# A change to a kernel

A Trainium2 kernel in raw Bass. Each change is traced through the code before it is run; then its result is given, and at the end why.

## The inputs

From the reference program:

~~~python
kernel_name = 'mk_adaln_d1_jaxref_r8_2db6c0'
_drawn_inputs = setup_inputs
def setup_inputs(seed: int=0):
    np.random.seed(seed)
    _w = jnp.asarray
    def _L0_attn_setup():
        import jax, jax.numpy as jnp
        import numpy as np
        BH = 32
        BW = 32
        key = jax.random.key(seed)
        k1, k2, k3, k4 = jax.random.split(key, 4)
        B, S, K, N = (2, 256, 512, 512)
        data = jax.random.normal(k1, (B, S, K), dtype=jnp.float32)
        weight = jax.random.normal(k2, (N, K), dtype=jnp.float32) * 0.02
        bias = jax.random.normal(k3, (N,), dtype=jnp.float32) * 0.02
        Nb, Kb = (N // BH, K // BW)
        block_on = jax.random.uniform(k4, (Nb, Kb)) < 0.3
        mask = jnp.repeat(jnp.repeat(block_on, BH, axis=0), BW, axis=1).astype(jnp.int32)
        return {'data': data, 'mask': mask, 'weight': weight, 'bias': bias}
    _L0_attn_in = _L0_attn_setup()
    def _L0_ffn_setup():
        import jax, jax.numpy as jnp
        import numpy as np
        DIM = 512
        HID = 1376
        R = 16
        SCALING = 32.0 / 16.0
        def _lora_linear(x, w, a, b):
            base = jnp.einsum('bsd,od->bso', x, w)
            low = jnp.einsum('bsr,or->bso', jnp.einsum('bsd,rd->bsr', x, a), b)
            return base + low * SCALING
        key = jax.random.key(seed)
        ks = jax.random.split(key, 10)
        s_in = 1.0 / np.sqrt(DIM)
        s_hid = 1.0 / np.sqrt(HID)
        return {'x': jax.random.normal(ks[0], (4, 256, DIM), jnp.float32), 'w1': jax.random.normal(ks[1], (HID, DIM), jnp.float32) * s_in, 'w3': jax.random.normal(ks[2], (HID, DIM), jnp.float32) * s_in, 'w2': jax.random.normal(ks[3], (DIM, HID), jnp.float32) * s_hid, 'lora_A1': jax.random.normal(ks[4], (R, DIM), jnp.float32) * s_in, 'lora_B1': jax.random.normal(ks[5], (HID, R), jnp.float32) * 0.02, 'lora_A3': jax.random.normal(ks[6], (R, DIM), jnp.float32) * s_in, 'lora_B3': jax.random.normal(ks[7], (HID, R), jnp.float32) * 0.02, 'lora_A2': jax.random.normal(ks[8], (R, HID), jnp.float32) * s_hid, 'lora_B2': jax.random.normal(ks[9], (DIM, R), jnp.float32) * 0.02}
    _L0_ffn_in = _L0_ffn_setup()
    _L0_c = _w((lambda *s: np.random.randn(*s).astype(np.float32) * 0.05)(2, 512))
    _L0_wmod = _w((lambda *s: np.random.randn(*s).astype(np.float32) * 0.05)(512, 6 * 512) * 512 ** (-0.5))
    _d = {'L0_attn_data': _L0_attn_in['data'], 'L0_attn_mask': _L0_attn_in['mask'], 'L0_attn_weight': _L0_attn_in['weight'], 'L0_attn_bias': _L0_attn_in['bias'], 'L0_ffn_w1': _L0_ffn_in['w1'], 'L0_ffn_w3': _L0_ffn_in['w3'], 'L0_ffn_w2': _L0_ffn_in['w2'], 'L0_ffn_lora_A1': _L0_ffn_in['lora_A1'], 'L0_ffn_lora_B1': _L0_ffn_in['lora_B1'], 'L0_ffn_lora_A3': _L0_ffn_in['lora_A3'], 'L0_ffn_lora_B3': _L0_ffn_in['lora_B3'], 'L0_ffn_lora_A2': _L0_ffn_in['lora_A2'], 'L0_ffn_lora_B2': _L0_ffn_in['lora_B2'], 'L0_c': _L0_c, 'L0_wmod': _L0_wmod}
    _x0 = _d['L0_attn_data']
    _d['L0_attn_data'] = jax.random.normal(jax.random.fold_in(jax.random.key(seed), 1), (2, 512, 512), dtype=_x0.dtype)
    del _x0
    return _d
def setup_inputs(seed=0):
    import zlib
    import numpy as np
    out = dict(_drawn_inputs(seed))
    spreads = {}
    factors = {'L0_attn_bias': 8.0}
    for name, (base, spread) in spreads.items():
        noise = np.random.default_rng([zlib.crc32(name.encode()), seed]).standard_normal(out[name].shape)
        drawn = base * np.exp(spread * noise) if base else spread * noise
        out[name] = jnp.asarray(drawn.astype(out[name].dtype))
    for name, factor in factors.items():
        out[name] = (out[name] * factor).astype(out[name].dtype)
    return out
~~~

## The kernel

This version passes the check below. Parts that the changes do not touch are left out, as marked.

~~~python
from contextlib import ExitStack
import numpy as np
import concourse.bass as bass
from concourse import mybir
P = 128
ALU = mybir.AluOpType
ACT = mybir.ActivationFunctionType
AX = mybir.AxisListType
F32 = mybir.dt.float32
F32R = mybir.dt.float32r
I32 = mybir.dt.int32
B, S, D, HID, R = 2, 512, 512, 1376, 16
BLOCK = 32
SCALING = 32.0 / 16.0
EPS = 1e-05
GATE_MIN = 0.25
KT = D // P
T = S // P
TILES = B * T
NORMS = 2 * TILES
HT = -(-HID // P)
# ... lines 22 to 31 stand in the diff
LORA_CUTS = [(LORA_B13, LORA_A13), (LORA_A13, LORA_A2), (LORA_A2, LORA_B2), (LORA_B2, LORA_COLS)]
BLOCK_ONES, KEEP_B, KEEP_A, KEEP_BIAS = 0, P, P + 1, P + 2
# ... lines 34 to 53 stand in the diff
    wmod_rows = wmod.rearrange("(k p) n -> p k n", p=P)
    with ExitStack() as ctx:
        def sb(name, shape, dt=F32, at=ctx):
            return at.enter_context(nc.sbuf_tensor(name, shape, dt))
        def sem(name):
            return ctx.enter_context(nc.semaphore(name))
        xt = sb("xt", [P, B, T, D])
        ht_hi = [sb(f"ht_hi{b}", [P, KT, S], F32R) for b in range(B)]
        ht_lo = [sb(f"ht_lo{b}", [P, KT, S], F32R) for b in range(B)]
        work = sb("work", [P, WORK, D])
        raw = sb("raw", [P, SLOTS, D])
        g = sb("g", [P, S])
        g_hi = [sb(f"g_hi{n}", [P, S], F32R) for n in range(2)]
# ... lines 67 to 78 stand in the diff
        rstd = sb("rstd", [P, NORMS])
        minus_half = sb("minus_half", [P, 1])
        def weight_tiles(js, at):
            for j in js:
                for n in range(2):
                    up_hi[n].append(sb(f"w{n}_hi{j}", [P, KT, WIDTH[j]], F32R, at))
                    up_lo[n].append(sb(f"w{n}_lo{j}", [P, KT, WIDTH[j]], F32R, at))
                down_hi.append(sb(f"w2_hi{j}", [P, D], F32R, at))
                down_lo.append(sb(f"w2_lo{j}", [P, D], F32R, at))
# ... lines 88 to 125 stand in the diff
        parts_ready = sem("parts_ready")
        mask_summed = sem("mask_summed")
        mask_out = sem("mask_out")
        block_on_ready = sem("block_on_ready")
        wa_masked = sem("wa_masked")
# ... lines 131 to 143 stand in the diff
        exponent_ready = sem("exponent_ready")
        variance_ready = sem("variance_ready")
        rstd_ready = sem("rstd_ready")
        normed = sem("normed")
        turned = sem("turned")
        h_ready = sem("h_ready")
        h_high_ready = sem("h_high_ready")
        h_low_ready = sem("h_low_ready")
        attn_out = sem("attn_out")
        attn_gated = sem("attn_gated")
        x1_ready = sem("x1_ready")
        merge_out = sem("merge_out")
        merged = sem("merged")
        w_high_ready = sem("w_high_ready")
        w_ready = sem("w_ready")
# ... lines 159 to 164 left out
        down_out = sem("down_out")
        down_gated = sem("down_gated")
# ... lines 167 to 175 stand in the diff
        def weight_parts(r):
            j, n = divmod(r, 3)
            if n < 2:
                src = raw[:, r % SLOTS, 0:KT * WIDTH[j]].rearrange("p (k n) -> p k n", k=KT)
                return src, up_hi[n][j][:], up_lo[n][j][:]
            return raw[0:WIDTH[j], r % SLOTS], down_hi[j][0:WIDTH[j]], down_lo[j][0:WIDTH[j]]
        def tile_of(i):
            return (i % TILES) // T, i % T
        block = ctx.enter_context(nc.Block())
# ... lines 185 to 197 stand in the diff
                    sp.wait_ge(w_ready, r - SLOTS + 1)
                sp.dma_start(raw[:, r % SLOTS], ffn[r]).then_inc(raw_loaded[r % SLOTS], 16)
            for n in range(TILES):
                sp.wait_ge(x2_ready, n + 1)
                sp.dma_start(out_rows[n // T, :, n % T], xt[:, n // T, n % T]).then_inc(stored, 16)
# ... lines 203 to 208 stand in the diff
                pool.wait_ge(moments_ready, i + 1)
                nc.gpsimd.tensor_scalar(var_eps[:, i:i + 1], moments[:, i, 1:2], EPS, None,
                                        ALU.add).then_inc(variance_ready, 1)
                pool.wait_ge(variance_ready, i + 1)
                nc.gpsimd.tensor_tensor(rstd[:, i:i + 1], var_eps[:, i:i + 1], minus_half[:],
                                        ALU.pow).then_inc(rstd_ready, 1)
            def low(i):
                b, t = tile_of(i)
                pool.wait_ge(h_high_ready, i + 1)
# ... lines 218 to 281 stand in the diff
                if i >= TILES:
                    act.wait_ge(attn_out, T * (b + 1))
                nc.scalar.activation(ht_hi[b][:, :, t * P:(t + 1) * P],
                                     work[:, i % WORK].rearrange("p (k s) -> p k s", k=KT),
                                     ACT.Copy).then_inc(h_high_ready, 1)
            def weight_high(r):
# ... lines 288 to 307 stand in the diff
                more = s + 2 < HT
                if more:
                    weight_high(3 * (s + 2))
# ... lines 311 to 313 left out
                nc.scalar.activation(g[0:w], up_a[0:w], ACT.Silu).then_inc(silu_ready, 1)
                if more:
                    weight_high(3 * (s + 2) + 1)
                act.wait_ge(g_ready, s + 1)
# ... lines 318 to 325 stand in the diff
                b, t = tile_of(i)
                if i < TILES:
                    dve.wait_ge(x_loaded[b], 16)
                else:
                    dve.wait_ge(x1_ready, i - TILES + 1)
                if i >= 2:
                    dve.wait_ge(moments_ready, i - 1)
                nc.vector.bn_stats(stats[:, i % 2], xt[:, b, t]).then_inc(stats_ready, 1)
                dve.wait_ge(stats_ready, i + 1)
                nc.vector.bn_aggr(moments[:, i], stats[:, i % 2]).then_inc(moments_ready, 1)
            def norm(i):
                b, t = tile_of(i)
                dve.wait_ge(rstd_ready, i + 1)
                if i >= WORK:
# ... lines 340 to 390 stand in the diff
                cols = D if r % 3 == 2 else KT * WIDTH[r // 3]
                dve.wait_ge(raw_loaded[r % SLOTS], 16 * (r // SLOTS + 1))
                dve.wait_ge(merge_out, r + 1)
                w = raw[0:rows, r % SLOTS, 0:cols]
                nc.vector.scalar_tensor_tensor(w, side[SIDE[("merge", r)] % 2][0:rows, 0:cols], SCALING, w,
                                               ALU.mult, ALU.add).then_inc(merged, 1)
            def weight_low(r):
                src, high, low = weight_parts(r)
                dve.wait_ge(w_high_ready, r + 1)
                nc.vector.tensor_tensor(low, src, f32(high), ALU.subtract).then_inc(w_ready, 1)
# ... lines 401 to 414 stand in the diff
            moment(2)
# ... lines 416 to 425 stand in the diff
            dve.wait_ge(mask_out, 1)
# ... lines 427 to 494 stand in the diff
                if s + 2 <= HT:
                    if more:
                        merge(3 * (s + 2))
                    weight_low(3 * (s + 2) - 1)
                if more:
                    merge(3 * (s + 2) + 1)
                    weight_low(3 * (s + 2))
                dve.wait_ge(silu_ready, s + 1)
                dve.wait_ge(h3_out, s + 1)
                nc.vector.tensor_tensor(g[0:w], up_b[0:w], g[0:w], ALU.mult).then_inc(g_ready, 1)
                if more:
                    merge(3 * (s + 2) + 2)
                    weight_low(3 * (s + 2) + 1)
# ... lines 508 to 520 stand in the diff
            for n in range(T, TILES):
                down_end(n)
        @block.tensor
        def _(pe):
            def free_side(job):
# ... lines 526 to 532 stand in the diff
                pe.wait_ge(normed, i + 1)
                for k in range(KT):
                    last = nc.tensor.transpose(dst[:, k * P:(k + 1) * P], work[:, i % WORK, k * P:(k + 1) * P],
# ... lines 536 to 569 stand in the diff
                w = WIDTH[j]
                dst = free_side(("merge", r))
                if n < 2:
                    rows = slice(n * RANKS, (n + 1) * RANKS)
                    for k in range(KT):
                        last = nc.tensor.matmul(dst[:, k * w:(k + 1) * w],
                                                parts[rows, LORA_A13 + k * P:LORA_A13 + (k + 1) * P],
                                                parts[rows, LORA_B13 + j * P:LORA_B13 + j * P + w],
                                                start=True, stop=True)
                else:
                    rows = slice((j % 2) * RANKS, (j % 2 + 1) * RANKS)
                    at = LORA_A2 + (j // 2) * P
                    last = nc.tensor.matmul(dst[0:w], parts[rows, at:at + w], parts[rows, LORA_B2:LORA_B2 + D],
                                            start=True, stop=True)
                last.then_inc(merge_out, 1)
            def up(s, n, dst, signal):
                b, j = divmod(s, HT)
                w = WIDTH[j]
                pe.wait_ge(w_ready, 3 * j + n + 1)
                for k in range(KT):
                    nc.tensor.matmul(dst[0:w], up_hi[n][j][:, k], ht_hi[b][:, k], start=(k == 0), stop=False)
                    nc.tensor.matmul(dst[0:w], up_hi[n][j][:, k], ht_lo[b][:, k], start=False, stop=False)
                    last = nc.tensor.matmul(dst[0:w], up_lo[n][j][:, k], ht_hi[b][:, k], start=False,
                                            stop=(k == KT - 1))
                last.then_inc(signal, 1)
            def down(s, t):
                b, j = divmod(s, HT)
                w = WIDTH[j]
# ... lines 598 to 607 stand in the diff
                last = nc.tensor.matmul(acc[t][:], lo, down_hi[j][0:w], start=False, stop=(j == HT - 1))
# ... lines 609 to 654 stand in the diff
                    pe.wait_ge(h_low_ready, NORMS)
                if more:
                    merge(3 * (s + 2))
                if s:
                    pe.wait_ge(silu_ready, s)
                up(s, 0, up_a, h1_out)
                if more:
                    merge(3 * (s + 2) + 1)
                if s:
                    pe.wait_ge(g_ready, s)
                up(s, 1, up_b, h3_out)
                if more:
                    merge(3 * (s + 2) + 2)
# ... lines 668 to 677 stand in the diff
    def by_feature(m):
        return m.reshape(KT, P, -1).transpose(1, 0, 2)
    ffn = np.zeros((3 * HT, P, D), np.float32)
    for j, w in enumerate(WIDTH):
        for n, up in enumerate((w1, w3)):
# ... lines 683 to 687 left out
    for n, (a, b) in enumerate(((a1, b1), (a3, b3))):
        rows = slice(n * RANKS, (n + 1) * RANKS)
        lora[rows, LORA_B13:LORA_B13 + HID] = stack(b.T)
        lora[rows, LORA_A13:LORA_A13 + D] = stack(a)
        lora[rows, LORA_B2:LORA_B2 + D] = stack(b2.T)
    for j, w in enumerate(WIDTH):
        at = LORA_A2 + (j // 2) * P
# ... lines 695 to 701 left out
    return {
# ... lines 703 to 705 left out
        "bias": np.tile(bias, (2, 1)),
# ... lines 707 to 730 left out
~~~

## The check

Each version is built for the chip and then run in the instruction-level simulator with its race detector on. The run must end, and the outputs must be finite and agree with the reference within bounds. A version can fail by a data race, a semaphore race, a deadlock, NaN or inf, wrong values, a read of memory that it has not written, or a refusal by the build. The simulator fills memory that was never written with NaN and refuses most reads of bytes that still belong to an earlier tile.

## Change 1, to the kernel above

~~~diff
--- before.py
+++ after.py
@@ -22,10 +22,15 @@
 WIDTH = [min(P, HID - j * P) for j in range(HT)]
 NB = D // BLOCK
 SLOTS = 5
-WORK = 3
+WORK = 4
 EARLY_TILES = 2
 RANKS = 4 * R
-SHIFT_A, SCALE_A, GATE_A, SHIFT_F, SCALE_F, GATE_F = (n * KT for n in range(6))
+SHIFT_A, SCALE_A, GATE_A, SHIFT_F, SCALE_F, GATE_F = range(6)
+QUAD = 32
+BOTH = 0
+MOD_PASSES = [[(SHIFT_A, BOTH), (SCALE_A, BOTH)],
+              [(GATE_A, 1), (GATE_A, 2), (GATE_F, 1), (GATE_F, 2)],
+              [(SHIFT_F, BOTH), (SCALE_F, BOTH)]]
 A2_COLS = -(-HT // 2) * P
 LORA_B13, LORA_A13, LORA_A2, LORA_B2 = 0, HID, HID + D, HID + D + A2_COLS
 LORA_COLS = LORA_B2 + D
@@ -34,20 +39,21 @@
 CONST_COLS = P + 3
 MERGES = [("merge", r) for r in range(3 * HT)]
 def side_jobs():
-    jobs = [("mask", 0), ("mod", 0), ("mod", 1), ("gate", 0), ("gate", 1)]
-    jobs += [("norm", i) for i in (4, 5, 6, 7)] + [("mod", 2)]
-    jobs += [("norm", 8), ("norm", 9), MERGES[0], ("norm", 10), MERGES[1], MERGES[2], ("norm", 11)]
-    jobs += MERGES[3:6]
-    for j in range(HT):
-        jobs += MERGES[3 * (j + 2):3 * (j + 3)]
-        if j < T:
-            jobs.append(("norm", NORMS - T + j))
-        elif j < T + B:
-            jobs.append(("gate", B + j - T))
+    def norm(i):
+        return ("norm", i)
+    def attn(a):
+        return ("attn", a)
+    jobs = [("mod", 0), ("cols", 0), ("mask", 0), ("mod", 1), norm(4), norm(5), ("mod", 2), norm(6), ("cols", 1),
+            norm(7), attn(4), norm(8), attn(5), norm(9), MERGES[0], norm(10), MERGES[1], norm(11), *MERGES[2:6]]
+    for s in range(HT):
+        jobs += MERGES[3 * (s + 2):3 * (s + 3)]
+        if s < 2:
+            jobs.append(attn(T + 2 + s))
+        elif s < 2 + T:
+            jobs.append(norm(NORMS - T + s - 2))
     return jobs
 SIDE_JOBS = side_jobs()
 SIDE = {job: n for n, job in enumerate(SIDE_JOBS)}
-MOD_PARTS = [(SHIFT_A, 2 * KT), (GATE_A, KT), (SHIFT_F, 3 * KT)]
 def build(nc, x, mask, weight, bias, ffn, lora, c, wmod, identity, consts, out):
     x_rows = x.rearrange("(b p t) d -> b p t d", b=B, p=P)
     out_rows = out.rearrange("b (p t) d -> b p t d", p=P)
@@ -67,12 +73,8 @@
         g_lo = [sb(f"g_lo{n}", [P, S], F32R) for n in range(2)]
         gate_row = sb("gate_row", [P, B, D])
         parts = sb("parts", [P, LORA_COLS], F32R)
-        ident = sb("ident", [P, P])
-        mod = sb("mod", [P, 6 * KT, B])
-        one_plus = sb("one_plus", [P, 2 * KT, B])
-        gates = sb("gates", [P, 2 * KT, B])
-        gate_sign = sb("gate_sign", [P, KT, B])
-        gate_size = sb("gate_size", [P, KT, B])
+        shift = sb("shift", [P, 2, KT, B])
+        one_plus = sb("one_plus", [P, 2, KT, B])
         stats = sb("stats", [P, 2, 6])
         moments = sb("moments", [P, NORMS, 2])
         var_eps = sb("var_eps", [P, NORMS])
@@ -88,38 +90,38 @@
         up_hi, up_lo, down_hi, down_lo = [[], []], [[], []], [], []
         weight_tiles(range(EARLY_TILES), ctx)
         with ExitStack() as early:
-            const = sb("const", [P, CONST_COLS], at=early)
-            wmod_sb = sb("wmod_sb", [P, KT, 6 * D], at=early)
             mask_sb = sb("mask_sb", [P, KT, D], I32, at=early)
             wa = sb("wa", [P, KT, D], at=early)
-            wa_hi = sb("wa_hi", [P, KT, D], F32R, at=early)
-            wa_lo = sb("wa_lo", [P, KT, D], F32R, at=early)
+            wmod_sb = sb("wmod_sb", [P, KT, 6 * D], at=early)
             lora_raw = sb("lora_raw", [P, LORA_COLS], at=early)
+            const = sb("const", [P, CONST_COLS], at=early)
             mask_part = sb("mask_part", [P, KT * NB], at=early)
             block_on = sb("block_on", [P, KT * NB], at=early)
             ct = sb("ct", [P, KT, B], at=early)
-            silu_c = sb("silu_c", [P, KT, B], at=early)
+            silu_c = sb("silu_c", [P, KT, 1 + B, QUAD], at=early)
+            mod_rows = sb("mod_rows", [2 * QUAD, D], at=early)
+            gated = sb("gated", [P, D], at=early)
             bias_raw = sb("bias_raw", [2, D], at=early)
+            wa_hi = [sb(f"wa_hi{k}", [P, D], F32R, at=early) for k in range(KT)]
+            wa_lo = [sb(f"wa_lo{k}", [P, D], F32R, at=early) for k in range(KT)]
+            gates = sb("gates", [P, D], at=early)
+            ident = sb("ident", [P, P], at=early)
             bias_parts = sb("bias_parts", [2, D], F32R, at=early)
             ones = sb("ones", [2, P], F32R, at=early)
-            ones_f = sb("ones_f", [2, P], at=early)
         weight_tiles(range(EARLY_TILES, HT), ctx)
         acc = [ctx.enter_context(nc.psum_tensor(f"acc{t}", [P, D], F32)) for t in range(T)]
         up_a = ctx.enter_context(nc.psum_tensor("up_a", [P, S], F32))
         up_b = ctx.enter_context(nc.psum_tensor("up_b", [P, S], F32))
         side = [ctx.enter_context(nc.psum_tensor(f"side{n}", [P, 512], F32)) for n in range(2)]
-        attn_bank = [*acc, up_a, up_b, acc[0], acc[1]]
         c_loaded = sem("c_loaded")
         const_loaded = sem("const_loaded")
         ident_loaded = sem("ident_loaded")
         bias_loaded = sem("bias_loaded")
         mask_loaded = sem("mask_loaded")
-        wa_loaded = sem("wa_loaded")
         lora_loaded = sem("lora_loaded")
         silu_c_ready = sem("silu_c_ready")
         bias_high_ready = sem("bias_high_ready")
         bias_ready = sem("bias_ready")
-        ones_set = sem("ones_set")
         ones_ready = sem("ones_ready")
         parts_high_ready = sem("parts_high_ready")
         parts_kept = sem("parts_kept")
@@ -131,13 +133,13 @@
         wa_high_ready = sem("wa_high_ready")
         wa_ready = sem("wa_ready")
         mod_out = sem("mod_out")
-        mod_copied = sem("mod_copied")
-        mod_ready = sem("mod_ready")
+        gates_ready = sem("gates_ready")
+        cols_ready = sem("cols_ready")
+        cols_out = sem("cols_out")
+        gate_rows_read = sem("gate_rows_read")
+        mod_rows_ready = sem("mod_rows_ready")
+        silu_c_cleared = sem("silu_c_cleared")
         gate_sign_ready = sem("gate_sign_ready")
-        gate_size_ready = sem("gate_size_ready")
-        gate_ready = sem("gate_ready")
-        gate_spread = sem("gate_spread")
-        gate_out = sem("gate_out")
         gate_row_ready = sem("gate_row_ready")
         stats_ready = sem("stats_ready")
         moments_ready = sem("moments_ready")
@@ -167,9 +169,11 @@
         x2_ready = sem("x2_ready")
         stored = sem("stored")
         x_loaded = [sem(f"x_loaded{b}") for b in range(B)]
-        wmod_loaded = [sem(f"wmod_loaded{n}") for n in range(len(MOD_PARTS))]
+        wmod_a_loaded = [sem(f"wmod_a_loaded{k}") for k in range(KT)]
+        wmod_loaded = {n: sem(f"wmod_loaded{n}") for n in (GATE_A, GATE_F, SHIFT_F, SCALE_F)}
+        wa_loaded = [sem(f"wa_loaded{k}") for k in range(KT)]
         raw_loaded = [sem(f"raw_loaded{n}") for n in range(SLOTS)]
-        side_read = {"mask": block_on_ready, "mod": mod_copied, "gate": gate_row_ready, "norm": h_ready,
+        side_read = {"mask": block_on_ready, "cols": cols_ready, "norm": h_ready, "attn": attn_gated,
                      "merge": merged}
         def f32(ap):
             return ap.bitcast(F32)
@@ -185,13 +189,19 @@
         @block.sync
         def _(sp):
             sp.dma_start(xt[:, 0], x_rows[0]).then_inc(x_loaded[0], 16)
+            for k in range(KT):
+                sp.dma_start(wmod_sb[:, k, 0:2 * D], wmod_rows[:, k, 0:2 * D]).then_inc(wmod_a_loaded[k], 16)
             sp.dma_start(mask_sb[:], mask).then_inc(mask_loaded, 16)
-            sp.dma_start(wa[:], weight).then_inc(wa_loaded, 16)
-            for n, (first, count) in enumerate(MOD_PARTS):
-                cols = slice(first * P, (first + count) * P)
+            for k in range(KT):
+                sp.dma_start(wa[:, k], weight[:, k]).then_inc(wa_loaded[k], 16)
+            def load_vector(n):
+                cols = slice(n * D, (n + 1) * D)
                 sp.dma_start(wmod_sb[:, :, cols], wmod_rows[:, :, cols]).then_inc(wmod_loaded[n], 16)
-                if n == 1:
-                    sp.dma_start(xt[:, 1], x_rows[1]).then_inc(x_loaded[1], 16)
+            load_vector(GATE_A)
+            load_vector(GATE_F)
+            sp.dma_start(xt[:, 1], x_rows[1]).then_inc(x_loaded[1], 16)
+            load_vector(SHIFT_F)
+            load_vector(SCALE_F)
             sp.dma_start(lora_raw[:], lora).then_inc(lora_loaded, 16)
             for r in range(3 * HT):
                 if r >= SLOTS:
@@ -203,6 +213,7 @@
             sp.wait_ge(stored, 16 * TILES)
         @block.gpsimd
         def _(pool):
+            nc.gpsimd.memset(silu_c[:], 0.0).then_inc(silu_c_cleared, 1)
             nc.gpsimd.memset(minus_half[:], -0.5).then_inc(exponent_ready, 1)
             pool.wait_ge(exponent_ready, 1)
             def root(i):
@@ -218,64 +229,69 @@
                 nc.gpsimd.tensor_tensor(
                     ht_lo[b][:, :, t * P:(t + 1) * P], work[:, i % WORK].rearrange("p (k s) -> p k s", k=KT),
                     f32(ht_hi[b][:, :, t * P:(t + 1) * P]), ALU.subtract).then_inc(h_low_ready, 1)
-            def spread(n):
-                kind, b = divmod(n, B)
-                pool.wait_ge(gate_ready, kind + 1)
-                if kind:
-                    pool.wait_ge(attn_gated, T * (b + 1))
-                nc.gpsimd.tensor_copy(gate_row[:, b].rearrange("p (k m) -> p k m", k=KT),
-                                      gates[:, kind * KT:(kind + 1) * KT, b:b + 1].broadcast_to([P, KT, P])
-                                      ).then_inc(gate_spread, 1)
-            for i in range(WORK):
+            def gate_rows(n):
+                pool.wait_ge(gates_ready, 1)
+                pool.wait_ge(h_low_ready, T if n < B else TILES + T)
+                if n >= B:
+                    pool.wait_ge(attn_gated, T * (n - B + 1))
+                nc.gpsimd.partition_broadcast(gate_row[:, n % B], gates[n * QUAD:n * QUAD + 1]
+                                              ).then_inc(gate_row_ready, 1)
+                pool.wait_ge(gate_row_ready, n + 1)
+            for i in range(T):
                 root(i)
-            low(0)
-            root(3)
-            low(1)
-            low(2)
-            low(3)
+            for i in range(T):
+                low(i)
+            gate_rows(0)
+            gate_rows(1)
             root(4)
             root(5)
-            spread(0)
-            spread(1)
+            root(6)
             low(4)
-            root(6)
+            root(7)
+            root(8)
             low(5)
-            root(7)
+            root(9)
             low(6)
-            low(7)
-            root(8)
-            root(9)
-            low(8)
             root(10)
-            low(9)
-            for n, (lo, hi) in enumerate(LORA_CUTS):
-                keep = KEEP_A if n in (1, 2) else KEEP_B
-                pool.wait_ge(parts_high_ready, n + 1)
-                nc.gpsimd.tensor_scalar(parts[:, lo:hi], f32(parts[:, lo:hi]), const[:, keep:keep + 1], None,
-                                        ALU.mult).then_inc(parts_kept, 1)
-                pool.wait_ge(parts_kept, n + 1)
-                nc.gpsimd.tensor_tensor(parts[:, lo:hi], f32(parts[:, lo:hi]), lora_raw[:, lo:hi],
-                                        ALU.add).then_inc(parts_ready, 1)
             root(11)
-            low(10)
-            low(11)
+            for i in range(7, 12):
+                low(i)
             for i in range(TILES + T, NORMS):
                 root(i)
+            pool.wait_ge(rstd_ready, NORMS)
+            gate_rows(2)
+            gate_rows(3)
+            for i in range(TILES + T, NORMS):
                 low(i)
-            spread(2)
-            spread(3)
         @block.scalar
         def _(act):
             act.dma_start(ct[:], c).then_inc(c_loaded, 16)
+            act.dma_start(ident[:], identity).then_inc(ident_loaded, 16)
             act.dma_start(const[:], consts).then_inc(const_loaded, 16)
-            act.dma_start(ident[:], identity).then_inc(ident_loaded, 16)
             act.dma_start(bias_raw[:], bias).then_inc(bias_loaded, 16)
             act.wait_ge(c_loaded, 16)
-            nc.scalar.activation(silu_c[:], ct[:], ACT.Silu).then_inc(silu_c_ready, 1)
+            act.wait_ge(silu_c_cleared, 1)
+            nc.scalar.activation(silu_c[:, :, BOTH, 0:B], ct[:], ACT.Silu).then_inc(silu_c_ready, 1)
+            nc.scalar.activation(silu_c[:, :, 1:1 + B, 0], ct[:], ACT.Silu).then_inc(silu_c_ready, 1)
             act.wait_ge(bias_loaded, 16)
             nc.scalar.activation(bias_parts[:], bias_raw[:], ACT.Copy).then_inc(bias_high_ready, 1)
-            act.wait_ge(wa_masked, 1)
-            nc.scalar.activation(wa_hi[:], wa[:], ACT.Copy).then_inc(wa_high_ready, 1)
+            def modulation(n):
+                act.wait_ge(mod_out, 2 * n + 1)
+                if n:
+                    act.wait_ge(cols_out, n)
+                nc.scalar.activation(mod_rows[:], side[SIDE[("mod", 2 * n)] % 2][0:2 * QUAD], ACT.Copy
+                                     ).then_inc(mod_rows_ready, 1)
+            def modulate(i):
+                b, t = tile_of(i)
+                second = i // TILES
+                act.wait_ge(turned, i + 1)
+                act.wait_ge(cols_ready, second + 1)
+                src = side[SIDE[("norm", i)] % 2] if i >= T else acc[i]
+                for k in range(KT):
+                    last = nc.scalar.activation(
+                        work[:, i % WORK, k * P:(k + 1) * P], src[:, k * P:(k + 1) * P], ACT.Identity,
+                        bias=shift[:, second, k, b:b + 1], scale=one_plus[:, second, k, b:b + 1])
+                last.then_inc(h_ready, 1)
             def high(i):
                 b, t = tile_of(i)
                 act.wait_ge(h_ready, i + 1)
@@ -288,20 +304,42 @@
                 act.wait_ge(merged, r + 1)
                 src, dst, _ = weight_parts(r)
                 nc.scalar.activation(dst, src, ACT.Copy).then_inc(w_high_ready, 1)
-            for i in range(T):
+            modulation(0)
+            for i in range(2):
+                modulate(i)
                 high(i)
-            for i in range(T, TILES + 2):
+            for k in range(KT):
+                act.wait_ge(wa_masked, k + 1)
+                nc.scalar.activation(wa_hi[k][:], wa[:, k], ACT.Copy).then_inc(wa_high_ready, 1)
+            for i in range(2, T):
+                modulate(i)
                 high(i)
-                if i == TILES - 1:
-                    act.wait_ge(lora_loaded, 16)
-                    for lo, hi in LORA_CUTS:
-                        nc.scalar.activation(parts[:, lo:hi], lora_raw[:, lo:hi], ACT.Copy).then_inc(parts_high_ready, 1)
+            act.wait_ge(mod_out, 2)
+            src = side[SIDE[("mod", 1)] % 2]
+            nc.scalar.activation(gated[:], src[:], ACT.Copy).then_inc(gate_rows_read, 1)
+            nc.scalar.activation(g[:], src[:], ACT.Abs, scale=2.0).then_inc(gate_rows_read, 1)
+            modulate(4)
+            high(4)
+            modulate(5)
+            high(5)
+            modulation(1)
+            modulate(6)
+            high(6)
+            modulate(7)
+            high(7)
+            act.wait_ge(lora_loaded, 16)
+            for lo, hi in LORA_CUTS:
+                nc.scalar.activation(parts[:, lo:hi], lora_raw[:, lo:hi], ACT.Copy).then_inc(parts_high_ready, 1)
+            for i in (8, 9):
+                modulate(i)
+                high(i)
             weight_high(0)
+            modulate(10)
             high(10)
             weight_high(1)
-            weight_high(2)
+            modulate(11)
             high(11)
-            for r in range(3, 6):
+            for r in range(2, 6):
                 weight_high(r)
             for s in range(B * HT):
                 w = WIDTH[s % HT]
@@ -318,8 +356,9 @@
                 nc.scalar.activation(g_hi[s % 2][0:w], g[0:w], ACT.Copy).then_inc(g_high_ready, 1)
                 if more:
                     weight_high(3 * (s + 2) + 2)
-                if s < T:
-                    high(TILES + T + s)
+                if 2 <= s < 2 + T:
+                    modulate(TILES + T + s - 2)
+                    high(TILES + T + s - 2)
         @block.vector
         def _(dve):
             def moment(i):
@@ -340,51 +379,22 @@
                     dve.wait_ge(h_low_ready, i - WORK + 1)
                 nc.vector.tensor_scalar(work[:, i % WORK], xt[:, b, t], moments[:, i, 0:1], rstd[:, i:i + 1],
                                         ALU.subtract, ALU.mult).then_inc(normed, 1)
-            def modulate(i):
-                b, t = tile_of(i)
-                second = i // TILES
-                dve.wait_ge(turned, i + 1)
-                src = side[SIDE[("norm", i)] % 2] if i >= T else acc[i]
-                for k in range(KT):
-                    last = nc.vector.tensor_scalar(
-                        work[:, i % WORK, k * P:(k + 1) * P], src[:, k * P:(k + 1) * P],
-                        one_plus[:, KT * second + k, b:b + 1],
-                        mod[:, (SHIFT_F if second else SHIFT_A) + k, b:b + 1], ALU.mult, ALU.add)
-                last.then_inc(h_ready, 1)
-            def modulation(n):
-                first, count = MOD_PARTS[n]
-                dve.wait_ge(mod_out, n + 1)
-                nc.vector.tensor_copy(mod[:, first:first + count].rearrange("p n b -> p (n b)"),
-                                      side[SIDE[("mod", n)] % 2][:, 0:count * B]).then_inc(mod_copied, 1)
-                dve.wait_ge(mod_copied, n + 1)
-            def scale_plus_one(first, n):
-                nc.vector.tensor_scalar(one_plus[:, n * KT:(n + 1) * KT], mod[:, first:first + KT], 1.0, None,
-                                        ALU.add).then_inc(mod_ready, 1)
-                dve.wait_ge(mod_ready, n + 1)
-            def gate(first, n):
-                src = mod[:, first:first + KT]
-                nc.vector.tensor_scalar(gate_sign[:], src, 0.0, 2.0, ALU.is_ge, ALU.mult).then_inc(gate_sign_ready, 1)
-                nc.vector.scalar_tensor_tensor(gate_size[:], src, -1.0, src, ALU.mult, ALU.max
-                                               ).then_inc(gate_size_ready, 1)
-                dve.wait_ge(gate_size_ready, 2 * n + 1)
-                nc.vector.tensor_scalar(gate_size[:], gate_size[:], GATE_MIN, None, ALU.max
-                                        ).then_inc(gate_size_ready, 1)
-                dve.wait_ge(gate_sign_ready, n + 1)
-                dve.wait_ge(gate_size_ready, 2 * n + 2)
-                nc.vector.scalar_tensor_tensor(gates[:, n * KT:(n + 1) * KT], gate_sign[:], -1.0, gate_size[:],
-                                               ALU.add, ALU.mult).then_inc(gate_ready, 1)
-            def gate_rows(n):
-                dve.wait_ge(gate_out, n + 1)
-                nc.vector.tensor_copy(gate_row[:, n % B], side[SIDE[("gate", n)] % 2][:]).then_inc(gate_row_ready, 1)
-                dve.wait_ge(gate_row_ready, n + 1)
+            def columns(n):
+                dve.wait_ge(cols_out, n + 1)
+                src = side[SIDE[("cols", n)] % 2][:, 0:KT * 2 * QUAD].rearrange("p (k g b) -> p k g b", k=KT, g=2)
+                nc.vector.tensor_copy(shift[:, n], src[:, :, 0, 0:B])
+                nc.vector.tensor_scalar(one_plus[:, n], src[:, :, 1, 0:B], 1.0, None, ALU.add
+                                        ).then_inc(cols_ready, 1)
             def attn_end(a):
                 b, t = divmod(a, T)
                 dve.wait_ge(attn_out, a + 1)
                 if a:
                     dve.wait_ge(x1_ready, a)
-                nc.vector.tensor_tensor(g[:], attn_bank[a][:], gate_row[:, b], ALU.mult).then_inc(attn_gated, 1)
+                dve.wait_ge(gate_row_ready, b + 1)
+                src = side[SIDE[("attn", a)] % 2] if a >= T else acc[a]
+                nc.vector.tensor_tensor(gated[:], src[:], gate_row[:, b], ALU.mult).then_inc(attn_gated, 1)
                 dve.wait_ge(attn_gated, a + 1)
-                nc.vector.tensor_tensor(xt[:, b, t], g[:], xt[:, b, t], ALU.add).then_inc(x1_ready, 1)
+                nc.vector.tensor_tensor(xt[:, b, t], gated[:], xt[:, b, t], ALU.add).then_inc(x1_ready, 1)
             def merge(r):
                 src, _, _ = weight_parts(r)
                 rows = WIDTH[r // 3] if r % 3 == 2 else P
@@ -401,14 +411,12 @@
             def down_end(n):
                 b, t = divmod(n, T)
                 dve.wait_ge(down_out, n + 1)
+                dve.wait_ge(gate_row_ready, B + b + 1)
                 if n >= WORK:
                     dve.wait_ge(x2_ready, n - WORK + 1)
                 nc.vector.tensor_tensor(work[:, n % WORK], acc[t][:], gate_row[:, b], ALU.mult).then_inc(down_gated, 1)
                 dve.wait_ge(down_gated, n + 1)
                 nc.vector.tensor_tensor(xt[:, b, t], work[:, n % WORK], xt[:, b, t], ALU.add).then_inc(x2_ready, 1)
-            nc.vector.memset(ones_f[:], 1.0).then_inc(ones_set, 1)
-            dve.wait_ge(ones_set, 1)
-            nc.vector.tensor_copy(ones[:], ones_f[:]).then_inc(ones_ready, 1)
             moment(0)
             moment(1)
             norm(0)
@@ -416,10 +424,13 @@
             norm(1)
             moment(3)
             norm(2)
+            norm(3)
             dve.wait_ge(const_loaded, 16)
+            nc.vector.tensor_scalar(ones[:], const[0:2, 0:P], 0.0, 1.0, ALU.mult, ALU.add).then_inc(ones_ready, 1)
             dve.wait_ge(bias_high_ready, 1)
             nc.vector.scalar_tensor_tensor(bias_parts[:], f32(bias_parts[:]), const[0:2, KEEP_BIAS:KEEP_BIAS + 1],
                                            bias_raw[:], ALU.mult, ALU.add).then_inc(bias_ready, 1)
+            columns(0)
             dve.wait_ge(mask_loaded, 16)
             nc.vector.tensor_reduce(mask_part[:], mask_sb[:].rearrange("p k (n c) -> p (k n) c", c=BLOCK),
                                     AX.X, ALU.add).then_inc(mask_summed, 1)
@@ -427,68 +438,61 @@
             nc.vector.tensor_scalar(block_on[:], side[SIDE[("mask", 0)] % 2][:, 0:KT * NB], 0.0, None,
                                     ALU.is_gt).then_inc(block_on_ready, 1)
             dve.wait_ge(block_on_ready, 1)
-            dve.wait_ge(wa_loaded, 16)
-            wa_blocks = wa[:].rearrange("p k (n c) -> p (k n) c", c=BLOCK)
-            nc.vector.tensor_tensor(wa_blocks, wa_blocks, block_on[:].unsqueeze(2).broadcast_to([P, KT * NB, BLOCK]),
-                                    ALU.mult).then_inc(wa_masked, 1)
-            dve.wait_ge(wa_high_ready, 1)
-            nc.vector.tensor_tensor(wa_lo[:], wa[:], f32(wa_hi[:]), ALU.subtract).then_inc(wa_ready, 1)
-            modulation(0)
-            scale_plus_one(SCALE_A, 0)
-            modulate(0)
-            norm(3)
-            modulate(1)
-            modulate(2)
-            modulate(3)
+            def mask_weight(k):
+                dve.wait_ge(wa_loaded[k], 16)
+                blocks = wa[:, k].rearrange("p (n c) -> p n c", c=BLOCK)
+                nc.vector.tensor_tensor(blocks, blocks,
+                                        block_on[:, k * NB:(k + 1) * NB].unsqueeze(2).broadcast_to([P, NB, BLOCK]),
+                                        ALU.mult).then_inc(wa_masked, 1)
+            mask_weight(0)
+            for k in range(KT):
+                if k + 1 < KT:
+                    mask_weight(k + 1)
+                dve.wait_ge(wa_high_ready, k + 1)
+                nc.vector.tensor_tensor(wa_lo[k][:], wa[:, k], f32(wa_hi[k][:]), ALU.subtract).then_inc(wa_ready, 1)
+            dve.wait_ge(gate_rows_read, 2)
+            nc.vector.tensor_scalar(gated[:], gated[:], 0.0, -0.5, ALU.is_ge, ALU.add
+                                    ).then_inc(gate_sign_ready, 1)
+            dve.wait_ge(gate_sign_ready, 1)
+            nc.vector.scalar_tensor_tensor(gates[:], g[:], 2 * GATE_MIN, gated[:], ALU.max, ALU.mult
+                                           ).then_inc(gates_ready, 1)
+            dve.wait_ge(gates_ready, 1)
             moment(4)
+            norm(4)
             moment(5)
-            modulation(1)
-            gate(GATE_A, 0)
-            norm(4)
-            gate_rows(0)
-            gate_rows(1)
+            norm(5)
             attn_end(0)
-            modulate(4)
-            norm(5)
             moment(6)
+            norm(6)
             attn_end(1)
-            modulate(5)
-            norm(6)
             moment(7)
+            norm(7)
+            moment(8)
             attn_end(2)
-            modulate(6)
-            norm(7)
+            moment(9)
             attn_end(3)
-            modulate(7)
-            moment(8)
-            modulation(2)
-            scale_plus_one(SCALE_F, 1)
-            gate(GATE_F, 1)
+            moment(10)
+            moment(11)
+            columns(1)
             norm(8)
-            moment(9)
-            modulate(8)
             norm(9)
-            moment(10)
+            for n, (lo, hi) in enumerate(LORA_CUTS):
+                keep = KEEP_A if n in (1, 2) else KEEP_B
+                dve.wait_ge(parts_high_ready, n + 1)
+                nc.vector.scalar_tensor_tensor(parts[:, lo:hi], f32(parts[:, lo:hi]), const[:, keep:keep + 1],
+                                               lora_raw[:, lo:hi], ALU.mult, ALU.add).then_inc(parts_ready, 1)
             attn_end(4)
-            modulate(9)
             norm(10)
-            moment(11)
+            attn_end(5)
+            norm(11)
             merge(0)
-            modulate(10)
-            norm(11)
-            merge(1)
-            weight_low(0)
-            attn_end(5)
-            merge(2)
-            weight_low(1)
-            modulate(11)
-            for r in range(3, 6):
+            for r in range(1, 6):
                 merge(r)
                 weight_low(r - 1)
-            attn_end(6)
-            attn_end(7)
             moment(12)
             norm(12)
+            moment(13)
+            norm(13)
             for s in range(B * HT):
                 w = WIDTH[s % HT]
                 more = s + 2 < HT
@@ -508,13 +512,10 @@
                 dve.wait_ge(g_high_ready, s + 1)
                 nc.vector.tensor_tensor(g_lo[s % 2][0:w], g[0:w], f32(g_hi[s % 2][0:w]),
                                         ALU.subtract).then_inc(g_low_ready, 1)
-                if s < T:
-                    modulate(TILES + T + s)
-                    if s + 1 < T:
-                        moment(TILES + T + s + 1)
-                        norm(TILES + T + s + 1)
-                elif s < T + B:
-                    gate_rows(B + s - T)
+                if s < 2:
+                    attn_end(T + 2 + s)
+                    moment(TILES + T + 2 + s)
+                    norm(TILES + T + 2 + s)
                 if s == HT:
                     for n in range(T):
                         down_end(n)
@@ -526,7 +527,10 @@
                 n = SIDE[job]
                 if n >= 2:
                     kind, index = SIDE_JOBS[n - 2]
-                    pe.wait_ge(side_read[kind], index + 1)
+                    if kind == "mod":
+                        pe.wait_ge(*((gate_rows_read, 2) if index == 1 else (mod_rows_ready, index // 2 + 1)))
+                    else:
+                        pe.wait_ge(side_read[kind], index + 1)
                 return side[n % 2]
             def turn(i):
                 dst = free_side(("norm", i)) if i >= T else acc[i]
@@ -536,34 +540,36 @@
                                                ident[:])
                 last.then_inc(turned, 1)
             def modulation(n):
-                first, count = MOD_PARTS[n]
                 dst = free_side(("mod", n))
-                pe.wait_ge(wmod_loaded[n], 16)
-                for m in range(count):
-                    for k in range(KT):
-                        last = nc.tensor.matmul(dst[:, m * B:(m + 1) * B],
-                                                wmod_sb[:, k, (first + m) * P:(first + m + 1) * P], silu_c[:, k],
+                for k in range(KT):
+                    if n == 0:
+                        pe.wait_ge(wmod_a_loaded[k], 16)
+                    for q, (vector, variant) in enumerate(MOD_PASSES[n]):
+                        if n and k == 0:
+                            pe.wait_ge(wmod_loaded[vector], 16)
+                        last = nc.tensor.matmul(dst[q * QUAD:(q + 1) * QUAD], silu_c[:, k, variant],
+                                                wmod_sb[:, k, vector * D:(vector + 1) * D],
                                                 start=(k == 0), stop=(k == KT - 1))
                 last.then_inc(mod_out, 1)
-            def gate_rows(n):
-                dst = free_side(("gate", n))
-                pe.wait_ge(gate_spread, n + 1)
+            def columns(n):
+                dst = free_side(("cols", n))
+                pe.wait_ge(mod_rows_ready, n + 1)
                 for k in range(KT):
-                    last = nc.tensor.transpose(dst[:, k * P:(k + 1) * P], gate_row[:, n % B, k * P:(k + 1) * P],
-                                               ident[:])
-                last.then_inc(gate_out, 1)
+                    last = nc.tensor.transpose(dst[:, k * 2 * QUAD:(k + 1) * 2 * QUAD],
+                                               mod_rows[:, k * P:(k + 1) * P], ident[0:2 * QUAD, 0:2 * QUAD])
+                last.then_inc(cols_out, 1)
             def attention(a):
                 b, t = divmod(a, T)
-                dst = attn_bank[a]
+                dst = free_side(("attn", a)) if a >= T else acc[a]
                 pe.wait_ge(h_low_ready, a + 1)
-                if a >= T + 2:
-                    pe.wait_ge(attn_gated, a - T - 1)
                 nc.tensor.matmul(dst[:], ones[:], bias_parts[:], start=True, stop=False)
                 for k in range(KT):
+                    if a == 0:
+                        pe.wait_ge(wa_ready, k + 1)
                     hi, lo = (h[b][:, k, t * P:(t + 1) * P] for h in (ht_hi, ht_lo))
-                    nc.tensor.matmul(dst[:], hi, wa_hi[:, k], start=False, stop=False)
-                    nc.tensor.matmul(dst[:], hi, wa_lo[:, k], start=False, stop=False)
-                    last = nc.tensor.matmul(dst[:], lo, wa_hi[:, k], start=False, stop=(k == KT - 1))
+                    nc.tensor.matmul(dst[:], hi, wa_hi[k][:], start=False, stop=False)
+                    nc.tensor.matmul(dst[:], hi, wa_lo[k][:], start=False, stop=False)
+                    last = nc.tensor.matmul(dst[:], lo, wa_hi[k][:], start=False, stop=(k == KT - 1))
                 last.then_inc(attn_out, 1)
             def merge(r):
                 j, n = divmod(r, 3)
@@ -598,10 +604,7 @@
                 pe.wait_ge(g_low_ready, s + 1)
                 pe.wait_ge(w_ready, 3 * j + 3)
                 if j == 0:
-                    if b:
-                        pe.wait_ge(down_gated, t + 1)
-                    else:
-                        pe.wait_ge(attn_gated, TILES)
+                    pe.wait_ge(*((down_gated, t + 1) if b else (attn_gated, t + 1)))
                 hi, lo = (h[s % 2][0:w, t * P:(t + 1) * P] for h in (g_hi, g_lo))
                 nc.tensor.matmul(acc[t][:], hi, down_hi[j][0:w], start=(j == 0), stop=False)
                 nc.tensor.matmul(acc[t][:], hi, down_lo[j][0:w], start=False, stop=False)
@@ -609,46 +612,40 @@
                 if j == HT - 1:
                     last.then_inc(down_out, 1)
             pe.wait_ge(ident_loaded, 16)
-            for i in range(WORK):
+            for i in range(T):
                 turn(i)
+            pe.wait_ge(silu_c_ready, 2)
+            modulation(0)
+            columns(0)
             pe.wait_ge(const_loaded, 16)
             pe.wait_ge(mask_summed, 1)
             nc.tensor.matmul(free_side(("mask", 0))[:, 0:KT * NB], const[:, BLOCK_ONES:BLOCK_ONES + P], mask_part[:],
                              start=True, stop=True).then_inc(mask_out, 1)
-            pe.wait_ge(silu_c_ready, 1)
-            modulation(0)
-            pe.wait_ge(wa_ready, 1)
             pe.wait_ge(ones_ready, 1)
             pe.wait_ge(bias_ready, 1)
-            turn(3)
             attention(0)
+            attention(1)
             modulation(1)
-            attention(1)
-            gate_rows(0)
-            gate_rows(1)
             attention(2)
             turn(4)
+            attention(3)
             turn(5)
-            attention(3)
+            modulation(2)
             turn(6)
+            columns(1)
+            turn(7)
             attention(4)
-            turn(7)
-            modulation(2)
+            turn(8)
             attention(5)
-            turn(8)
-            attention(6)
             turn(9)
-            attention(7)
             pe.wait_ge(parts_ready, len(LORA_CUTS))
             merge(0)
             turn(10)
             merge(1)
-            merge(2)
             turn(11)
-            for r in range(3, 6):
+            for r in range(2, 6):
                 merge(r)
             pe.wait_ge(h_low_ready, TILES + T)
-            pe.wait_ge(attn_gated, T + 2)
             for s in range(B * HT):
                 more = s + 2 < HT
                 if s == HT:
@@ -668,10 +665,10 @@
                 if s:
                     for t in range(T):
                         down(s - 1, t)
-                if s < T:
-                    turn(TILES + T + s)
-                elif s < T + B:
-                    gate_rows(B + s - T)
+                if s < 2:
+                    attention(T + 2 + s)
+                elif s < 2 + T:
+                    turn(TILES + T + s - 2)
             for t in range(T):
                 down(B * HT - 1, t)
 def launch_inputs(x, mask, weight, bias, w1, w3, w2, a1, b1, a3, b3, a2, b2, c, wmod):
~~~

### Trace

1. The diff, in order.
- Constants: `WORK` 3→4, vector numbering, `QUAD`, `MOD_PASSES`.
- `side_jobs`: new order of `side[0]`/`side[1]`, with "cols" and "attn" jobs.
- SBUF: `shift`, smaller `one_plus`; `ident` and `gates` move into `early`; `wa_hi`/`wa_lo` become lists; `silu_c`, `mod_rows`, `gated` are new or reshaped.
- PSUM: `attn_bank` goes; attention 4..7 uses `side`.
- Semaphores: `cols_*`, `mod_rows_ready`, `gate_rows_read`, `gates_ready`, `silu_c_cleared`, per-k load semaphores.
- Sync: split loads. Pool: `gate_rows` with `partition_broadcast`; the LoRA work leaves. ACT: `modulation`, `modulate`. DVE: `columns`, `mask_weight`, gate arithmetic, LoRA parts.
- PE: row-form modulation, column transposes, attention 6 and 7 inside the main loop.

2. Does it fit? Bytes per partition: xt 16384, ht 32768, work 8192, raw 10240, g 2048, g_hi 4096, g_lo 4096, gate_row 4096, parts 12672: 94592. Small ones, rounded to 32: 480. Two early weight tiles: 24576. Late tiles: 8 × 12288 + 10240 = 108544. The early group totals 108460, less than that. Sum 228192, below 229376 (224 KiB). The old sum was about 226912, also beyond 208 KiB, so that reserve is not deducted here. It fits.

3. Is the modulation matmul legal and right? `dst[q * QUAD:(q + 1) * QUAD]` starts at partitions 0, 32, 64, 96; lhsT is [128, 32], rhs [128, 512], one bank. Four groups are open at once in one bank. The Trainium skill's PSUM page clears written bits per bank × quadrant, so `start=(k == 0)` in each quadrant leaves the others alone. `silu_c` is cleared by Pool, ACT waits `silu_c_cleared`, and PE waits `silu_c_ready, 2`. All 128 rows of mod 1 are written. Closed.

4. Gate formula: ACT gives `g` = 2|x| and `gated` = x. DVE forms ±0.5, then max(2|x|, 0.5) × ±0.5, which is sign × max(|x|, 0.25), with zero positive as before. Rows 0, 32, 64, 96 are (A, b0), (A, b1), (F, b0), (F, b1), matching `gates[n * QUAD:n * QUAD + 1]`. Values agree.

5. Columns: a transpose of [64, 128] gives 64 columns per k, 256 in all. The view (k g b) takes shift at g=0 and scale at g=1, b 0:2. The copy into `shift` has no increment; the following `tensor_scalar` carries `cols_ready`. VectorE is strict FIFO, and the replaced `modulate` signalled a run of DVE writes on its last one in the same manner. `mod_rows` is rewritten after `cols_out, 1`.

6. Side slots: mod0 0, cols0 1, mask 2, mod1 3, norm4 4, norm5 5, mod2 6, norm6 7, cols1 8, norm7 9, attn4 10, norm8 11, attn5 12, norm9 13, M0 14, norm10 15, M1 16, norm11 17, M2..M5 18..21. PE issues exactly this order. Waits: mask on `mod_rows_ready` 1, norm5 on `gate_rows_read` 2, cols1 on `mod_rows_ready` 2, attn4 on `cols_ready` 2, M0 on `attn_gated` 6. In the loop, attn6 is slot 25 and waits merged 8; M10, slot 27, waits `attn_gated` 7; norm12, slot 33, waits merged 14. Each bank is drained before reuse.

7. Does it deadlock? `gate_rows(0)` needs `gates_ready`, which needs mod1, which follows attention 0 and 1, which need `wa_ready` 4 and low 0, 1; Pool has issued those already. norm4 needs root4, after gate_rows(1). norm8 needs low4 and root8; Pool has low4, root7, root8. norm10 needs low6 and root10. Pool root14 needs moment14, at DVE s=0 after attn_end(6), which PE supplies at the end of s=0; norm14 needs h_low 11 and norm15 h_low 12, both before the late roots. No cycle.

8. Reuse of ht and acc: `high(12)` waits `attn_out, 8`, so attention 6 and 7 still find their tiles. `attention(a)` into `acc[a]` waits h_low a+1, after ACT read that bank. down(0, t) waits `attn_gated, t + 1`. Closed.

9. The late weight tiles reuse the bytes of `early`. Early offsets: mask_sb 0, wa 8192, wmod_sb 16384, lora_raw 65536, const 78208, then 256, 256, 32, silu_c 1536, mod_rows 2048, gated 2048, bias_raw 2048, so wa_hi starts at 86956, wa_lo at 95148, gates 103340..105388, ident ..105900, bias_parts ..107948, ones ..108460. Tiles j=2..9 take 12288 each from 0; j=10 starts at 98304: w0_hi10 ..99840, w0_lo10 ..101376, w1_hi10 ..102912, w1_lo10 ..104448, w2_hi10 ..106496. Rounding of const moves this by only 20 bytes.

10. Which late readers precede those writes? Tile j is filled at s=j-2. wa_hi/wa_lo and ones: attention 7 at s=1, and DVE waits `attn_out, 8`. ident: turn(15) at s=5; ACT waits `turned, 16` before s=8. gated: DVE at s=1, tile 8 at s=6. These close.

11. Is the read of `gates` ordered too? Pool reads it in `gate_rows(2)` and `gate_rows(3)`, partitions 64 and 96, after `rstd_ready` 16, `h_low_ready` 12 and `attn_gated` 8. At s=8, DVE runs `weight_low(31)`, writing w1_lo10 on all partitions, bytes 102912..104448, over the first 1108 bytes of gates; ACT runs `weight_high(32)`, writing w2_hi10 on partitions 0..95, over the rest. Those writes must wait for something Pool signals after the reads.

12. The Pool signals after the reads are `gate_row_ready` 3 and 4 and `h_low_ready` 13..16. DVE waits `gate_row_ready, B + b + 1` only in `down_end`, first at s=11. DVE's last norm, norm15 at s=1, waits `rstd_ready` 16 and `h_low_ready` 12, both before the reads. PE waits `h_low_ready, NORMS` only at s == HT = 11. ACT's `modulate` and `high` for 12..15 wait `turned`, `cols_ready`, `h_ready`, `attn_out`; none comes from Pool. Sync's loads follow `w_ready`. Left-out lines 311 to 313 sit in ACT's silu step just before `up_a` is read, and no printed Pool signal is aimed there. So no chain leads from these reads to the s=8 writes. In time the reads probably fall near s=1, but nothing enforces it.

13. Was this safe before? The old `gates` lay outside `early`, so moving it created the overlap. `lora_raw`, also reused, is now read by ACT and DVE and drained before s=5.

14. Forecast: values, slots, space and progress hold. The unordered pair is Pool's `partition_broadcast` from `gates` against DVE's write of w1_lo10 (and ACT's of w2_hi10) on the same bytes. A detector that works from ordering reports a data race; the remaining doubt is whether it flags accesses far apart in time.

Verdict before the run: it fails with a data race (chance of passing: 23 in 100).

### Result

The version failed with a data race.

~~~text
RaceCondition: Single-core race (core 0)
WRITE(w1_lo10) without proper synchronization with prior op READ(gates) which is Pool instruction #57, but this WRITE is only synchronized with Pool instructions through #55.
Prior Instruction I-251 :  PL PartitionBroadcast wait:S[attn_gated]>=4 out=[dt.float32@gate_row_set:[[1024, 128], [1, 512]]] in=[dt.float32@gates_set+32768:[[512, 1], [1, 512]]] isa_opcode=240 verify=True op_name=PartitionBroadcast _channels=128  update:S[gate_row_ready]++1
Current Instruction I-1030 : DVE TensorTensor wait:S[w_high_ready]>=32 out=[dt.float32r@w1_lo10_set:[[384, 128], [1, 384]]] in=[dt.float32@raw_set+512:[[2560, 128], [1, 384]], dt.float32@w1_hi10_set:[[384, 128], [1, 384]]] op=AluOpType.subtract  update:S[w_ready]++1
~~~

## Trying a fix

Steps 11 and 12 found this: Pool #57, reading `gates` at offset 32768 (partition 64), is `gate_rows(2)`; the DVE write behind `w_high_ready` 32 is `weight_low(31)`. DVE must wait for `gate_row_ready` 4 before `merge(32)`, whose `merged` count also orders ACT's write of `w2_hi10`.

~~~diff
--- before.py
+++ after.py
@@ -517,4 +517,6 @@
                     moment(TILES + T + 2 + s)
                     norm(TILES + T + 2 + s)
+                elif s == T:
+                    dve.wait_ge(gate_row_ready, 2 * B)
                 if s == HT:
                     for n in range(T):
~~~

At the end of s=4 DVE waits for both late broadcasts, before the s=8 writes of `w1_lo10`; ACT inherits the order through `merged` 33. Pool needs `rstd_ready` 16, `h_low_ready` 12 and `attn_gated` 8, all supplied by work issued through s=1, so no cycle forms. No space is added. The remaining risk is a later fault that the stopped run never reached; the `work` reuse in `down_end` appears ordered through `h_low_ready` 16 and `down_out`. Chance of passing: 88 in 100.

The patched version passed the check.

The run confirms that the printed wait orders the reads of `gates` before tile 10 reuses the bytes; the patched version was not run on a chip. It cures the fault. "before `merge(32)`" is not the only place: DVE could wait just before `weight_low(31)` if ACT also waited before `weight_high(32)`. Placed at the end of s=4, the wait gives up DVE's freedom to run s=5 to s=7 ahead of the broadcasts.

## Why change 1 failed

The rule comes from the message and from the Trainium skill's overview: engines run in parallel and synchronise only through semaphores, so another engine may write a buffer's bytes again only when it is ordered, directly or through a chain of waits, after a signal that follows the last read. A late Pool could read weights as gates on a chip. The reads become ready around s = 1, so whether a real run is hit is unclear (not run). In the kernel before the change, `gates` lay outside `early`.

The trace in hindsight. The forecast was right, and steps 11 and 12 decided it. On recount, two details are false, and neither touches the verdict. Step 1 calls `one_plus` smaller, but [P, 2 * KT, B] and [P, 2, KT, B] hold the same number of elements. Step 10 says that tile j is filled at s=j-2, but its last part, w2_lo, is written by `weight_low(3 * (s + 2) - 1)` at s=j-1. The result settles step 14's doubt: the checker reports the pair although nothing shows the accesses close in time. Of the writers named there, the message confirms DVE's; ACT's w2_hi10 is likely, and the patched version orders both. The statement that the reads "probably fall near s=1" was a guess about time, and step 12 could not see lines 311 to 313; the message agrees that nothing there orders the read before DVE's write.

To carry over. When a buffer moves into a scope whose bytes are allocated again, list its last readers on every engine and find, for each reader, a completion signal after which every new write to those bytes is ordered, by its own wait or through a chain of waits (for a reader on the writer's own engine an explicit drain serves too); an earlier signal from the same engine does not cover a later read.
